# A change to a kernel

A Trainium2 kernel in raw Bass. Each change is traced through the code before it is run; then its result is given, and at the end why.

## The inputs

The reference program's inputs, by name, type and shape:

~~~text
x: float32 [8, 128, 256]
ctx_2048: float32 [8, 128, 256]
mask_SxS2_bc0: bool [128, 128]
mask_BxS2_bk0: bool [8, 128]
g_xattn: float32 [1]
g_ffn: float32 [1]
L0_xattn_Wq: float32 [256, 256]
L0_xattn_bq: float32 [256]
L0_xattn_Wk: float32 [64, 256]
L0_xattn_bk: float32 [64]
L0_xattn_Wv: float32 [64, 256]
L0_xattn_bv: float32 [64]
L0_xattn_Wo: float32 [256, 256]
L0_xattn_bo: float32 [256]
L0_ffn_router_w: float32 [256, 16]
L0_ffn_gate_w: float32 [16, 256, 96]
L0_ffn_up_w: float32 [16, 256, 96]
L0_ffn_down_w: float32 [16, 96, 256]
~~~

## The kernel

This version passes the check below. Parts that the changes do not touch are left out, as marked.

~~~python
import numpy as np
from contextlib import ExitStack
import concourse.bass as bass
from concourse import mybir
P = 128
NB = 8
L = 128
NT = NB * L
D = 256
DC = D // P
HD = 8
G = 8
R = 4
GH = G // 2
QR = GH * HD
NQ = 2
TH = NT // NQ
TPH = NB // NQ
E = 16
F = 96
EPS = 1e-5
# ... lines 22 to 27 stand in the diff
FT = E * F // P
WR = 2
GUC = 2 * DC * P
C_ID, C_G, C_IOTA, C_EPS, C_MH, C_ONE, C_N = 0, 128, 144, 160, 168, 176, 180
# ... lines 32 to 39 left out
def shape_constants():
    c = np.zeros((P, C_N), np.float32)
    p = np.arange(P)[:, None]
# ... lines 43 to 49 stand in the diff
    c[:, C_MH:C_MH + NB] = -0.5
    c[:, C_ONE] = 1.0
    return c
# ... lines 53 to 55 left out
def build(nc, x, ctx_in, m_qk, m_pad, g_x, g_f, Wq, bq, Wk, bk, Wv, bv, Wo, bo, Rw, Gw, Uw, Dw, consts, pick, out):
    es = ExitStack()
    with es:
        def sb(name, shape, dt=F32):
            return es.enter_context(nc.sbuf_tensor(name, shape, dt))
        def sem(name):
            return es.enter_context(nc.semaphore(name))
        cst = sb("cst", [P, C_N])
        ident = cst[:, C_ID:C_ID + P]
        ident_b = sb("ident_b", [P, P], BF16)
        x_sb = sb("x_sb", [P, NB, D])
        xb_sb = sb("xb_sb", [P, NB, D])
        c_sb = sb("c_sb", [P, NB, D])
        xn = sb("xn", [P, NB, D])
        wq_n = sb("wq_n", [P, DC, D])
        wkv_n = sb("wkv_n", [P, D])
        wo_n = sb("wo_n", [P, DC, D])
        NQW, NKW = DC * D, DC * P
        w_t = sb("w_t", [P, FT * P + NT], F32R)
        wq = [w_t[:, i * NQW:(i + 1) * NQW].rearrange("p (c n) -> p c n", c=DC) for i in range(2)]
        wkv = [w_t[:, 2 * NQW + i * NKW:2 * NQW + (i + 1) * NKW].rearrange("p (c n) -> p c n", c=DC) for i in range(2)]
        wo = [sb(f"wo{i}", [P, DC, D], F32R) for i in range(2)]
        rw_n = sb("rw_n", [P, DC, E])
# ... lines 79 to 87 stand in the diff
        kz = sb("kz", [P, KZ, G, L], F32R)
        vT = sb("vT", [P, NT])
        vz = sb("vz", [P, NB, G, VW])
        mqk_u = sb("mqk_u", [P, L], U8)
        pad_u = sb("pad_u", [P, NB * L], U8)
        mqk = sb("mqk", [P, L])
        padf = sb("padf", [P, NB * L])
        cmask = sb("cmask", [P, NB, L], BF16)
        bo_b = sb("bo_b", [P, D])
        gate = sb("gate", [P, 2])
        tg = sb("tg", [P, 2])
        stats = sb("stats", [P, NB, 6])
        mv = sb("mv", [P, NB, 2])
# ... lines 101 to 107 stand in the diff
        an = sb("an", [P, G, R, HD])
        aT = [sb(f"aT{i}", [P, DC, L], F32R) for i in range(2)]
        s16 = vT
# ... lines 111 to 123 left out
        q_flat = q4[:].rearrange("p h r n -> p (h r n)")
# ... lines 125 to 133 left out
        zero = sb("zero", [P, 1])
# ... lines 135 to 143 left out
        d_cst, d_wkv, d_wq, d_wo, d_ctx, d_x, d_b, d_bo, d_mask, d_gate, d_rw, d_pick = (
            sem(n) for n in ("d_cst", "d_wkv", "d_wq", "d_wo", "d_ctx", "d_x", "d_b", "d_bo", "d_mask", "d_gate",
                             "d_rw", "d_pick"))
        d_raw = [sem(f"d_raw{i}") for i in range(WR)]
        d_out = sem("d_out")
        pool_init = sem("pool_init")
        pool_step = sem("pool_step")
        mask_ok = sem("mask_ok")
        xb_ok = sem("xb_ok")
        kz_ok = sem("kz_ok")
        pick_ok = sem("pick_ok")
        var_ok = sem("var_ok")
# ... lines 156 to 164 stand in the diff
        st_done = sem("st_done")
        p_done = sem("p_done")
        pv_done = sem("pv_done")
        o_ok = sem("o_ok")
        masks_f = sem("masks_f")
        rw_ok = sem("rw_ok")
        vec = sem("vec")
        tg_ok = sem("tg_ok")
        dif_ok, e2_ok, c2_ok = sem("dif_ok"), sem("e2_ok"), sem("c2_ok")
        w_ok = sem("w_ok")
        g_done = sem("g_done")
        u_done = sem("u_done")
        u_free = sem("u_free")
        a_ok = sem("a_ok")
# ... lines 179 to 185 stand in the diff
        for b in range(NB):
            if b:
                AT_SLOT["MT", b] = G * b - 3
            AT_SLOT["TO", b, 0] = G * b + 7
            AT_SLOT["TO", b, 1] = G * b + 10
            AT_SLOT["AT", b] = G * b + 12
            AT_SLOT["WO", b] = G * b + 14
            AT_SLOT["YT", b] = G * b + 19
        ROUTE = {0: 48, 1: 77}
        for h, s in ROUTE.items():
            AT_SLOT["SC", h] = s
            AT_SLOT["SN", h] = s + 1
            AT_SLOT["CT", h] = s + 8
        ORDER = [(0, 0), (1, 0), (0, 1), (1, 1)] + [(t, h) for t in range(2, FT) for h in range(NQ)]
        LASTN = {t: max(n for n, (u, _) in enumerate(ORDER) if u == t) for t in range(FT)}
# ... lines 201 to 205 left out
            AT_SLOT["CB", n] = s
        LATER = sorted(AT_SLOT, key=lambda j: AT_SLOT[j])
        LATER += [("CB", n) for n in range(2, len(ORDER))]
# ... lines 209 to 216 stand in the diff
        def before(j):
            same = [k for k in JOBS[:jn[j]] if BANK[k] == BANK[j]]
# ... lines 219 to 224 stand in the diff
            return slice(h * TH, (h + 1) * TH)
        def pieces(t):
            out_, at = [], P * t
# ... lines 228 to 233 left out
        block = es.enter_context(nc.Block())
        @block.sync
        def _(sp):
# ... lines 237 to 244 stand in the diff
            sp.dma_start(c_sb[:, TPH:NB, :], ctx_in[TPH:NB].rearrange("b p d -> p b d")).then_inc(d_ctx, 16)
# ... lines 246 to 251 stand in the diff
                    sp.wait_ge(w_ok, t - WR + 1)
                s = t % WR
                for m, W in enumerate((Gw, Uw)):
                    for e, f0, f1, at in pieces(t):
# ... lines 256 to 261 stand in the diff
            sp.wait_ge(d_out, 16 * (NB // 2))
        raw_count = []
        for t in range(FT):
            raw_count.append(16 * (2 * len(pieces(t)) + 1) + (raw_count[t - WR] if t >= WR else 0))
        @block.gpsimd
        def _(pool):
# ... lines 268 to 271 left out
                pool.wait_ge(pool_step, n_own[0])
            def inverse_deviation(k, t0, n):
                pool.wait_ge(var_ok, k + 1)
# ... lines 275 to 289 stand in the diff
            def separate_keys(b):
                if b >= KZ:
                    pool.wait_ge(st_done, G * (b - KZ + 1))
                s = b % KZ
# ... lines 294 to 309 stand in the diff
            pool.wait_ge(d_bo, 16)
            step(pool.tensor_tensor(bo_b[:], bo_b[:], tg[:, 0:1].to_broadcast([P, D]), ALU.mult))
            pool.wait_ge(d_x, 32)
            pool.tensor_tensor(xb_sb[:], x_sb[:], bo_b[:].unsqueeze(1).to_broadcast([P, NB, D]), ALU.add).then_inc(xb_ok, 1)
            def split_weights(t):
                s = t % WR
                pool.wait_ge(d_raw[s], raw_count[t])
                if t == 0:
                    pool.wait_ge(job_done, jn["kv", 1] + 1)
                if t >= WR:
                    pool.wait_ge(y_done, LASTN[t - WR] + 1)
                gu = raw_gu[:, s]
                pool.tensor_tensor(w_gu[0][:, s], gu, zero[:].unsqueeze(2).unsqueeze(3).to_broadcast([P, 2, DC, P]), ALU.add)
                step(pool.tensor_tensor(w_d[0][:, s], raw_d[:, s], zero[:].to_broadcast([P, D]), ALU.add))
                pool.tensor_tensor(w_gu[1][:, s], gu, w_gu[0][:, s].bitcast(F32), ALU.subtract)
                pool.tensor_tensor(w_d[1][:, s], raw_d[:, s], w_d[0][:, s].bitcast(F32), ALU.subtract).then_inc(w_ok, 1)
# ... lines 326 to 332 stand in the diff
                    pool.memset(rw[1][:].bitcast(F32), 0.0).then_inc(pool_init, 1)
                    pool.wait_ge(job_done, jn["q", 1, 1] + 1)
                    step(pool.memset(w_t[:, 0:FT * P + NT].bitcast(F32), 0.0))
# ... lines 336 to 339 left out
                inverse_deviation(NQ + b, b, 1)
            for t in range(WR, FT):
                split_weights(t)
        @block.scalar
        def _(sc):
# ... lines 345 to 359 stand in the diff
                    ins = nc.scalar.copy(wkv[0], ps[:, 0:NKW].rearrange("p (c n) -> p c n", c=DC))
                elif k == "wq":
                    for c in range(DC):
                        ins = nc.scalar.copy(wq[0][:, c].rearrange("p (r g d) -> p r g d", r=R, g=G),
                                             ps[:, c * D:(c + 1) * D].rearrange("p (g r d) -> p r g d", g=G, r=R))
                elif k == "wo":
                    ins = nc.scalar.copy(wo[0][:], ps[:].rearrange("p (c n) -> p c n", c=DC))
                elif k in ("c", "x"):
# ... lines 368 to 387 stand in the diff
                    ins = nc.scalar.copy(aT[0][:], ps[:, 0:D].rearrange("p (c q) -> p c q", c=DC))
                elif k == "YT":
                    ins = nc.scalar.copy(xT[0][:, :, toks(j[1])], ps[:, 0:D].rearrange("p (c q) -> p c q", c=DC))
# ... lines 391 to 399 stand in the diff
                    sc.wait_ge(job_done, jn["TO", b - 1, hf] + 1)
                nc.scalar.copy(o_sb[:, hf], bank[4 + hf][:]).then_inc(o_ok, 1)
            def silu(n):
                sc.wait_ge(g_done, n + 1)
                if n >= 2:
                    sc.wait_ge(u_free, n - 1)
                nc.scalar.activation(act_g[:, n % 2], bank[0][:], ACT.Silu).then_inc(a_ok, 1)
            for s in range(SLOTS):
                if s < CH:
                    b, i = s // G, s % G
                    sc.wait_ge(st_done, s + 1)
                    if b and i % 4 == 0:
# ... lines 412 to 420 stand in the diff
                    copy_o(s // G - 1, 1)
                for h, at in ROUTE.items():
                    if s == at + 4:
                        sc.wait_ge(dif_ok, h + 1)
                        t = slice(h * TPH, (h + 1) * TPH)
# ... lines 426 to 432 left out
        def _(ve):
# ... lines 434 to 437 left out
            def settle():
                ve.wait_ge(vec, n_own[0])
# ... lines 440 to 446 left out
            def normalise(k, t0, n):
                ve.wait_ge(rstd_ok, k + 1)
                for t in range(t0, t0 + n):
                    ins = nc.vector.tensor_scalar(xn[:, t], x_sb[:, t], mv[:, t, 0:1], rstd[:, t:t + 1],
                                                  ALU.subtract, ALU.mult)
                ins.then_inc(xn_ok, 1)
            def minus(dst, ps, hi):
# ... lines 454 to 463 stand in the diff
                elif k == "wkv":
                    ins = minus(wkv[1], ps[:, 0:NKW].rearrange("p (c n) -> p c n", c=DC), wkv[0])
                elif k == "wq":
                    for c in range(DC):
                        ins = minus(wq[1][:, c].rearrange("p (r g d) -> p r g d", r=R, g=G),
                                    ps[:, c * D:(c + 1) * D].rearrange("p (g r d) -> p r g d", g=G, r=R),
                                    wq[0][:, c].rearrange("p (r g d) -> p r g d", r=R, g=G))
                elif k == "wo":
                    ins = minus(wo[1][:], ps[:].rearrange("p (c n) -> p c n", c=DC), wo[0][:])
                elif k in ("c", "x"):
                    t = cT if k == "c" else xT
                    ins = minus(t[1][:, j[2], half(j[1])], ps[:], t[0][:, j[2], half(j[1])])
                elif k == "kv":
                    s = half(j[1])
                    for hf in range(2):
                        minus_biased(k4[2 * QR:3 * QR, hf, s], ps[QR * hf:QR * (hf + 1), :],
# ... lines 480 to 505 stand in the diff
                    a = an[:, 4 * hf:4 * hf + 4].rearrange("p j r d -> p r j d")
                    ins = nc.vector.tensor_tensor(a, v[:, :, :, 0:HD], rden[:, hf].unsqueeze(3).to_broadcast([P, R, 4, HD]),
                                                  ALU.mult)
                elif k == "AT":
                    ins = minus(aT[1][:], ps[:, 0:D].rearrange("p (c q) -> p c q", c=DC), aT[0][:])
                elif k == "WO":
                    b = j[1]
                    if b == 0:
                        ve.wait_ge(xb_ok, 1)
                    ins = nc.vector.scalar_tensor_tensor(x_sb[:, b], ps[:, 0:D], tg[:, 0:1], xb_sb[:, b], ALU.mult, ALU.add)
                elif k == "YT":
                    s = toks(j[1])
                    ins = minus(xT[1][:, :, s], ps[:, 0:D].rearrange("p (c q) -> p c q", c=DC), xT[0][:, :, s])
                elif k == "SC":
                    ins = nc.vector.tensor_copy(s16[0:E, half(j[1])], ps[0:E, :])
                elif k == "SN":
                    t = slice(j[1] * TPH, (j[1] + 1) * TPH)
                    ins = nc.vector.tensor_copy(sn[:, t], ps[:, 0:TPH * E].rearrange("p (b e) -> p b e", b=TPH))
                elif k == "CT":
# ... lines 525 to 531 stand in the diff
                own(nc.vector.bn_stats(stats[:, t], x_sb[:, t]))
            settle()
# ... lines 534 to 557 stand in the diff
            def row_max(n):
                r, hf = n % G // 2, n % 2
                ve.wait_ge(s_done, n + 1)
                if n >= G:
                    ve.wait_ge(m_parts, n // G)
                nc.vector.tensor_reduce(mneg[:, r, 4 * hf:4 * hf + 4], bank[n % 2][:].rearrange("p (g k) -> p g k", g=4),
                                        X, ALU.max, negate=True).then_inc(max_ok, 1)
            def max_parts(b):
                ve.wait_ge(max_ok, G * (b + 1))
# ... lines 567 to 578 stand in the diff
                    own(nc.vector.max(top[:, t], sn[:, t]))
                settle()
                nc.vector.tensor_tensor(dif[:, t4], top[:, t4, 1], top[:, t4, 0], ALU.subtract).then_inc(dif_ok, 1)
# ... lines 582 to 585 left out
            def two_weights(h):
                t4 = slice(h * TPH, (h + 1) * TPH)
                ve.wait_ge(e2_ok, h + 1)
# ... lines 589 to 592 left out
                own(nc.vector.tensor_scalar(w1[:, t4], w1[:, t4], tg[:, 1:2], None, ALU.mult))
                settle()
                own(nc.vector.tensor_tensor(w2[:, t4], w1[:, t4], e2[:, t4], ALU.mult))
                settle()
            def expert_weights(h):
                t4 = slice(h * TPH, (h + 1) * TPH)
                iota = cst[:, C_IOTA:C_IOTA + E]
                for t in range(h * TPH, (h + 1) * TPH):
                    own(nc.vector.tensor_scalar(cb1[:, t], iota, topf[:, t, 0:1], w1[:, t:t + 1], ALU.is_equal, ALU.mult))
                    own(nc.vector.tensor_scalar(cb2[:, t], iota, topf[:, t, 1:2], w2[:, t:t + 1], ALU.is_equal, ALU.mult))
# ... lines 603 to 607 left out
                nc.vector.tensor_tensor(c2[:, t4, 1], comb[:, t4], c2[:, t4, 0].bitcast(F32), ALU.subtract).then_inc(c2_ok, 1)
            def hidden(n):
                ve.wait_ge(a_ok, n + 1)
                ve.wait_ge(u_done, n + 1)
                if n == 0:
                    ve.wait_ge(pv_done, 2 * NB)
                nc.vector.tensor_tensor(h_su, act_g[:, n % 2], bank[1][:], ALU.mult).then_inc(u_free, 1)
                j = ("CB", n)
                ve.wait_ge(u_free, n + 1)
                ve.wait_ge(job_done, jn[j] + 1)
# ... lines 618 to 624 stand in the diff
                settle()
                nc.vector.tensor_tensor(hl[:, n % 2], h_all, hh[:, n % 2].bitcast(F32), ALU.subtract).then_inc(h_ok, 1)
            for n in range(G):
                row_max(n)
# ... lines 629 to 635 stand in the diff
                    row_max(s + LEAD)
# ... lines 637 to 652 stand in the diff
                for h, at in ROUTE.items():
                    if s == at + 3:
# ... lines 655 to 659 left out
            for n in range(len(CB_SLOT), len(ORDER)):
                hidden(n)
                if n >= len(ORDER) - 1:
                    for y in range(NB // 2):
                        if y % 2 == 0:
                            ve.wait_ge(y_done, len(ORDER) - 1 + y // 2)
                        for t in (2 * y, 2 * y + 1):
                            ins = nc.vector.tensor_tensor(x_sb[:, t], bank[2 + y][:, t % 2 * D:(t % 2 + 1) * D], x_sb[:, t], ALU.add)
                        ins.then_inc(fin_ok, 1)
        @block.tensor
        def _(pe):
            def mm(dst, a, b, start, stop):
                return nc.tensor.matmul(dst, a, b, start=start, stop=stop, skip_group_check=True)
            def three(dst, st, mv_, chunks, first=True):
                terms = [(st[0], mv_[0]), (st[0], mv_[1]), (st[1], mv_[0])]
                last = None
                for c in range(chunks):
                    for k, (a, b) in enumerate(terms):
                        last = mm(dst, a(c), b(c), first and c == 0 and k == 0, c == chunks - 1 and k == 2)
# ... lines 679 to 691 stand in the diff
                        ins = nc.tensor.transpose(ps[:, c * P:(c + 1) * P], wkv_n[:, c * P:(c + 1) * P], ident)
                elif k in ("wq", "wo"):
                    src = wq_n if k == "wq" else wo_n
                    pe.wait_ge(d_wq if k == "wq" else d_wo, 16)
                    for c in range(DC):
                        for o in range(DC):
                            ins = nc.tensor.transpose(ps[:, c * D + o * P:c * D + (o + 1) * P],
                                                      src[:, o, c * P:(c + 1) * P], ident)
                elif k in ("c", "x"):
                    _, h, c = j
# ... lines 702 to 704 left out
                        pe.wait_ge(xn_ok, h + 1)
                    src = c_sb if k == "c" else xn
# ... lines 707 to 739 stand in the diff
                    pe.wait_ge(xn_ok, NQ + j[1] + 1)
# ... lines 741 to 752 stand in the diff
                    pe.wait_ge(c2_ok, j[1] + 1)
                    for t in range(TPH):
                        ins = nc.tensor.transpose(ps[0:2 * E, toks(t)],
# ... lines 756 to 762 stand in the diff
            for j in PHASE_A[:NA - 1]:
                job(j)
            def scores_q(n):
                b, r, hf = n // G, n % G // 2, n % 2
                if n >= 2:
# ... lines 768 to 787 stand in the diff
                    pe.wait_ge(o_ok, 2 * (b - 1) + hf + 1)
                for j in range(4):
                    ins = mm(bank[4 + hf][VW * j:VW * (j + 1), :], vz[:, b, 4 * hf + j], pT[:, hf, j], True, True)
                ins.then_inc(pv_done, 1)
            def up(n):
# ... lines 793 to 799 stand in the diff
                    if n:
                        pe.wait_ge(free, n)
                    three(bank[m][:], [lambda c, i=i: w_gu[i][:, s, m, c] for i in range(2)],
                          [lambda c, i=i: xT[i][:, c, half(h)] for i in range(2)], DC).then_inc(done, 1)
            def down(n):
                t, h = ORDER[n]
                s = t % WR
# ... lines 807 to 810 left out
                for u in range(TPH):
                    ins = three(bank[2 + (h * TPH + u) // 2][:, u % 2 * D:(u % 2 + 1) * D],
                                [lambda c, i=i: (hh, hl)[i][:, n % 2, toks(u)] for i in range(2)],
# ... lines 814 to 825 stand in the diff
                if s + LEAD < CH:
                    scores_q(s + LEAD)
# ... lines 828 to 831 left out
                for j in jobs_at(s):
                    job(j)
# ... lines 834 to 867 left out
~~~

## The check

Each version is built for the chip and then run in the instruction-level simulator with its race detector on. The run must end, and the outputs must be finite and agree with the reference within bounds. A version can fail by a data race, a semaphore race, a deadlock, NaN or inf, wrong values, a read of memory that it has not written, or a refusal by the build. The simulator fills memory that was never written with NaN and refuses most reads of bytes that still belong to an earlier tile.

## Change 1, to the kernel above

~~~diff
--- before.py
+++ after.py
@@ -22,6 +22,7 @@
 BIG = float(2 ** 100)
 SCALE = 1.0 / float(np.sqrt(np.float32(HD)))
 VW = 32
+KR = 3 * QR + 2 * G
 KZ = 3
 LEAD = 12
 CH = NB * G
@@ -43,7 +44,7 @@
     g = np.arange(G)[None, :]
     c[:, C_ID:C_ID + P] = np.eye(P)
     score = (p % QR // HD == g % GH) & (p < 3 * QR)
-    maxima = ((p - 3 * QR) % G == g) & (p >= 3 * QR) & (p < 3 * QR + 2 * G)
+    maxima = ((p - 3 * QR) % G == g) & (p >= 3 * QR) & (p < KR)
     c[:, C_G:C_G + G] = score | maxima
     c[:, C_IOTA:C_IOTA + E] = np.arange(E)
     c[:, C_EPS:C_EPS + NB] = EPS
@@ -79,9 +80,8 @@
         rw = [sb(f"rw{i}", [P, DC, P], F32R) for i in range(2)]
         xT = [sb(f"xT{i}", [P, DC, NT], F32R) for i in range(2)]
         cT = [sb(f"cT{i}", [P, DC, NT], F32R) for i in range(2)]
-        brow = sb("brow", [1, 384])
         NBC = 2 * R + 3
-        bperm = sb("bperm", [1, NBC * P])
+        bperm = sb("bperm", [NBC, P])
         bias = sb("bias", [P, 16])
         q4 = sb("q4", [P, 2, R, NT], F32R)
         k4 = sb("k4", [P, 2, NT], F32R)
@@ -101,7 +101,7 @@
         vare = sb("vare", [P, NB])
         rstd = sb("rstd", [P, NB])
         mneg = sb("mneg", [P, R, G])
-        mt = sb("mt", [P, R, 3 * QR + 2 * G], F32R)
+        mt = sb("mt", [P, R, KR], F32R)
         pT = sb("pT", [P, 2, G // 2, R * L])
         o_sb = sb("o_sb", [P, 2, R * L])
         rden = sb("rden", [P, 2, R, G // 2])
@@ -156,9 +156,11 @@
         rstd_ok = sem("rstd_ok")
         xn_ok = sem("xn_ok")
         brow_ok = sem("brow_ok")
+        d_k4, d_q4 = sem("d_k4"), sem("d_q4")
         job_done = sem("job_done")
         job_hi = sem("job_hi")
         job_lo = sem("job_lo")
+        mt_ok = sem("mt_ok")
         s_done = sem("s_done")
         max_ok = sem("max_ok")
         m_parts = sem("m_parts")
@@ -179,7 +181,7 @@
         h_ok = sem("h_ok")
         y_done = sem("y_done")
         fin_ok = sem("fin_ok")
-        PHASE_A = [("bias",), ("wkv",), ("c", 0, 0), ("c", 0, 1), ("kv", 0), ("wq",), ("x", 0, 0), ("x", 0, 1),
+        PHASE_A = [("wkv",), ("c", 0, 0), ("c", 0, 1), ("wq",), ("x", 0, 0), ("x", 0, 1), ("bias",), ("kv", 0),
                    ("q", 0, 0), ("q", 0, 1), ("MT", 0)]
         AT_SLOT = {("vn", 0): 0, ("c", 1, 0): 1, ("c", 1, 1): 2, ("x", 1, 0): 3, ("x", 1, 1): 4, ("wo",): 6,
                    ("kv", 1): 8, ("q", 1, 0): 9, ("q", 1, 1): 11, ("vn", 1): 16}
@@ -209,8 +211,15 @@
         JOBS = PHASE_A + LATER
         NA = len(PHASE_A)
         jn = {j: n for n, j in enumerate(JOBS)}
-        HI = [j for j in JOBS if j[0] in ("wkv", "wq", "wo", "c", "x", "kv", "q", "AT", "YT")]
-        hn = {j: n for n, j in enumerate(HI)}
+        ALL = (0, 1, 2, 3)
+        hn, count = {}, 0
+        for j in JOBS:
+            if j[0] in ("wkv", "wq", "wo", "c", "x", "kv", "q", "AT", "YT"):
+                hn[j] = count
+                count += 4 if j[0] == "q" else 1
+        ln = {j: n for n, j in enumerate(j for j in JOBS if j[0] != "MT")}
+        def emptied(j):
+            return (mt_ok, j[1] + 1) if j[0] == "MT" else (job_lo, ln[j] + 1)
         BANK = {j: 2 + n % 6 if n < NA - 1 else 6 + n % 2 for n, j in enumerate(JOBS)}
         def jbank(j):
             return bank[BANK[j]]
@@ -219,6 +228,9 @@
             return same[-1] if same else None
         def jobs_at(s):
             return [j for j in LATER if AT_SLOT.get(j) == s]
+        def takes_at(s):
+            return ([(j, (2, 3)) for j in jobs_at(s - 2) if j[0] == "q"] +
+                    [(j, (0, 1) if j[0] == "q" else ALL) for j in jobs_at(s - 1)])
         def toks(t):
             return slice(t * L, (t + 1) * L)
         def half(h):
@@ -237,8 +249,14 @@
             sp.dma_start(x_sb[:, 0:TPH, :], x[0:TPH].rearrange("b p d -> p b d")).then_inc(d_x, 16)
             sp.dma_start(c_sb[:, 0:TPH, :], ctx_in[0:TPH].rearrange("b p d -> p b d")).then_inc(d_ctx, 16)
             sp.dma_start(wq_n[:], Wq.rearrange("(o p) d -> p o d", p=P)).then_inc(d_wq, 16)
-            sp.dma_start(pad_u[:], m_pad.rearrange("(a b) k -> a (b k)", a=1).to_broadcast([P, NB * L])).then_inc(d_mask, 16)
-            sp.dma_start(mqk_u[:], m_qk).then_inc(d_mask, 16)
+            def copy_keys(h):
+                sp.wait_ge(job_hi, hn["kv", h] + 1)
+                sp.dma_start(k4[QR:2 * QR, :, half(h)].bitcast(F32), k4[0:QR, :, half(h)].bitcast(F32)).then_inc(d_k4, 16)
+            def copy_queries(h):
+                for r in range(R):
+                    sp.wait_ge(job_hi, hn["q", h, r // 2] + 2 * (r % 2 + 1))
+                    sp.dma_start(q4[2 * QR:3 * QR, :, r, half(h)].bitcast(F32),
+                                 q4[0:QR, :, r, half(h)].bitcast(F32)).then_inc(d_q4, 16)
             sp.wait_ge(d_x, 16)
             sp.dma_start(x_sb[:, TPH:NB, :], x[TPH:NB].rearrange("b p d -> p b d")).then_inc(d_x, 16)
             sp.wait_ge(d_ctx, 16)
@@ -246,6 +264,8 @@
             sp.dma_start(wo_n[:], Wo.rearrange("(o p) d -> p o d", p=P)).then_inc(d_wo, 16)
             sp.dma_start(rw_n[:], Rw.rearrange("(c p) e -> p c e", p=P)).then_inc(d_rw, 16)
             sp.dma_start(pick_n[:], pick).then_inc(d_pick, 16)
+            copy_keys(0)
+            copy_queries(0)
             sp.wait_ge(job_done, jn["c", 1, 1] + 1)
             for t in range(FT):
                 if t >= WR:
@@ -256,6 +276,9 @@
                         sp.dma_start(raw_gu[:, s, m, :, at:at + f1 - f0],
                                      W[e, :, f0:f1].rearrange("(c p) f -> p c f", p=P)).then_inc(d_raw[s], 16)
                 sp.dma_start(raw_d[:, s], Dw.rearrange("e f d -> (e f) d")[t * P:(t + 1) * P]).then_inc(d_raw[s], 16)
+                if t == WR - 1:
+                    copy_keys(1)
+                    copy_queries(1)
             for y in range(NB // 2):
                 sp.wait_ge(fin_ok, y + 1)
                 sp.dma_start(out[2 * y:2 * y + 2].rearrange("b p d -> p b d"), x_sb[:, 2 * y:2 * y + 2]).then_inc(d_out, 16)
@@ -275,15 +298,12 @@
                 step(pool.tensor_tensor(vare[:, t0:t0 + n], mv[:, t0:t0 + n, 1], cst[:, C_EPS:C_EPS + n], ALU.add))
                 pool.tensor_tensor(rstd[:, t0:t0 + n], vare[:, t0:t0 + n], cst[:, C_MH:C_MH + n],
                                    ALU.pow).then_inc(rstd_ok, 1)
-            pool.memset(q4[:, :, :, half(0)].bitcast(F32), 0.0)
-            pool.memset(bperm[:], 0.0).then_inc(pool_init, 1)
+            pool.memset(k4[:].bitcast(F32), 1.0)
+            pool.memset(zero[:], 0.0).then_inc(pool_init, 1)
+            pool.memset(vz[:], 0.0).then_inc(pool_init, 1)
             pool.wait_ge(d_cst, 16)
             inverse_deviation(0, 0, TPH)
-            pool.memset(k4[:].bitcast(F32), 1.0)
-            pool.memset(zero[:], 0.0).then_inc(pool_init, 1)
-            inverse_deviation(1, TPH, TPH)
-            pool.memset(vz[:], 0.0).then_inc(pool_init, 1)
-            pool.wait_ge(pool_init, 3)
+            pool.wait_ge(pool_init, 2)
             pool.memset(vz[:, :, :, HD:HD + 1], 1.0)
             pool.memset(mt[:].bitcast(F32), 0.0)
             pool.tensor_copy(ident_b[:], ident).then_inc(pool_init, 1)
@@ -294,16 +314,17 @@
                 for hf in range(2):
                     g = slice(GH * hf, GH * (hf + 1))
                     ins = pool.tensor_tensor(
-                        kz[:, s, g],
-                        k4[:, hf, toks(b)].bitcast(F32).unsqueeze(1).to_broadcast([P, GH, L]),
-                        cst[:, C_G + GH * hf:C_G + GH * (hf + 1)].unsqueeze(2).to_broadcast([P, GH, L]), ALU.mult)
+                        kz[0:KR, s, g],
+                        k4[0:KR, hf, toks(b)].bitcast(F32).unsqueeze(1).to_broadcast([KR, GH, L]),
+                        cst[0:KR, C_G + GH * hf:C_G + GH * (hf + 1)].unsqueeze(2).to_broadcast([KR, GH, L]), ALU.mult)
                     ins.then_inc(kz_ok, 1)
-            pool.wait_ge(job_lo, jn["kv", 0] + 1)
-            separate_keys(0)
             pool.wait_ge(masks_f, 2)
             pool.tensor_tensor(cmask[:], padf[:].rearrange("p (b k) -> p b k", b=NB),
                                mqk[:].unsqueeze(1).to_broadcast([P, NB, L]), ALU.add).then_inc(mask_ok, 1)
-            pool.memset(q4[:, :, :, half(1)].bitcast(F32), 0.0).then_inc(pool_init, 1)
+            pool.wait_ge(*emptied(("kv", 0)))
+            pool.wait_ge(d_k4, 16)
+            separate_keys(0)
+            inverse_deviation(1, TPH, TPH)
             separate_keys(1)
             separate_keys(2)
             pool.wait_ge(tg_ok, 1)
@@ -326,7 +347,8 @@
             for b in range(NB):
                 if b + KZ < NB:
                     if b + KZ == TPH:
-                        pool.wait_ge(job_lo, jn["kv", 1] + 1)
+                        pool.wait_ge(*emptied(("kv", 1)))
+                        pool.wait_ge(d_k4, 32)
                     separate_keys(b + KZ)
                 if b == 1:
                     pool.memset(rw[0][:].bitcast(F32), 0.0)
@@ -345,15 +367,18 @@
             sc.dma_start(cst[:], consts).then_inc(d_cst, 16)
             sc.dma_start(wkv_n[0:64, :], Wk).then_inc(d_wkv, 16)
             sc.dma_start(wkv_n[64:128, :], Wv).then_inc(d_wkv, 16)
-            sc.dma_start(brow[0:1, 0:256], bq.rearrange("(a n) -> a n", a=1)).then_inc(d_b, 16)
-            sc.dma_start(brow[0:1, 256:320], bk.rearrange("(a n) -> a n", a=1)).then_inc(d_b, 16)
-            sc.dma_start(brow[0:1, 320:384], bv.rearrange("(a n) -> a n", a=1)).then_inc(d_b, 16)
+            for hf in range(2):
+                sc.dma_start(bperm[hf * R:(hf + 1) * R, 0:QR].rearrange("r (g d) -> r g d", g=GH),
+                             bq.rearrange("(h g r d) -> h r g d", h=2, g=GH, r=R)[hf]).then_inc(d_b, 16)
+            sc.dma_start(bperm[2 * R:2 * R + 2, 0:QR], bk.rearrange("(h n) -> h n", h=2)).then_inc(d_b, 16)
+            sc.dma_start(bperm[NBC - 1:NBC, :].rearrange("a (u n) -> a u n", u=2),
+                         bv.rearrange("(a n) -> a n", a=1).unsqueeze(1).to_broadcast([1, 2, 64])).then_inc(d_b, 16)
             sc.dma_start(gate[:, 0:1], g_x.rearrange("(a n) -> a n", a=1).to_broadcast([P, 1])).then_inc(d_gate, 16)
             sc.dma_start(gate[:, 1:2], g_f.rearrange("(a n) -> a n", a=1).to_broadcast([P, 1])).then_inc(d_gate, 16)
             sc.dma_start(bo_b[:], bo.rearrange("(a n) -> a n", a=1).to_broadcast([P, D])).then_inc(d_bo, 16)
-            sc.wait_ge(d_gate, 32)
-            nc.scalar.activation(tg[:], gate[:], ACT.Tanh).then_inc(tg_ok, 1)
-            def high(j):
+            sc.dma_start(pad_u[:], m_pad.rearrange("(a b) k -> a (b k)", a=1).to_broadcast([P, NB * L])).then_inc(d_mask, 16)
+            sc.dma_start(mqk_u[:], m_qk).then_inc(d_mask, 16)
+            def high(j, parts=ALL):
                 sc.wait_ge(job_done, jn[j] + 1)
                 ps, k = jbank(j), j[0]
                 if k == "wkv":
@@ -368,20 +393,23 @@
                     ins = nc.scalar.copy((cT if k == "c" else xT)[0][:, j[2], half(j[1])], ps[:])
                 elif k == "kv":
                     if j[1] == 0:
-                        sc.wait_ge(pool_init, 2)
+                        sc.wait_ge(pool_init, 1)
                     for hf in range(2):
-                        for row in (0, QR):
-                            ins = nc.scalar.activation(k4[row:row + QR, hf, half(j[1])], ps[QR * hf:QR * (hf + 1), :],
-                                                       ACT.Identity, bias=bias[QR * hf:QR * (hf + 1), 2 * R + hf:2 * R + hf + 1])
+                        ins = nc.scalar.activation(k4[0:QR, hf, half(j[1])], ps[QR * hf:QR * (hf + 1), :],
+                                                   ACT.Identity, bias=bias[QR * hf:QR * (hf + 1), 2 * R + hf:2 * R + hf + 1])
                 elif k == "q":
-                    if j[2] == 0:
-                        sc.wait_ge(pool_init, 1 if j[1] == 0 else 5)
-                    for r2 in range(2):
-                        for hf in range(2):
-                            r, src = 2 * j[2] + r2, 2 * QR * r2 + QR * hf
-                            for row in (0, 2 * QR):
-                                ins = nc.scalar.activation(q4[row:row + QR, hf, r, half(j[1])], ps[src:src + QR, :],
-                                                           ACT.Identity, bias=bias[src:src + QR, 2 * r + hf:2 * r + hf + 1])
+                    for i in parts:
+                        hf, r, src = i % 2, 2 * j[2] + i // 2, QR * i
+                        ins = nc.scalar.activation(q4[0:QR, hf, r, half(j[1])], ps[src:src + QR, :], ACT.Identity,
+                                                   bias=bias[src:src + QR, hf * R + r:hf * R + r + 1])
+                        if i != parts[-1]:
+                            ins.then_inc(job_hi, 1)
+                elif k == "MT":
+                    rows = slice(3 * QR, KR)
+                    src = ps[rows, :].rearrange("p (r q) -> p r q", r=R)
+                    nc.scalar.copy(q4[rows, 0, :, toks(j[1])], src)
+                    nc.scalar.copy(q4[rows, 1, :, toks(j[1])], src).then_inc(mt_ok, 1)
+                    return
                 elif k == "AT":
                     if j[1]:
                         sc.wait_ge(job_done, jn["WO", j[1] - 1] + 1)
@@ -391,9 +419,12 @@
                 ins.then_inc(job_hi, 1)
             for j in PHASE_A:
                 if j == ("kv", 0):
-                    sc.wait_ge(job_lo, jn["bias",] + 1)
+                    sc.wait_ge(d_gate, 32)
+                    nc.scalar.activation(tg[:], gate[:], ACT.Tanh).then_inc(tg_ok, 1)
+                    sc.wait_ge(*emptied(("bias",)))
                 if j in hn:
                     high(j)
+            high(("MT", 0))
             def copy_o(b, hf):
                 sc.wait_ge(pv_done, 2 * b + hf + 1)
                 if b:
@@ -412,9 +443,9 @@
                         sc.wait_ge(pv_done, 2 * (b - 1) + i // 4 + 1)
                     nc.scalar.activation(pT[:, i // 4, i % 4, :], bank[2 + s % 2][:], ACT.Exp,
                                          scale=SCALE).then_inc(p_done, 1)
-                for j in jobs_at(s - 1):
-                    if j in hn:
-                        high(j)
+                for j, parts in takes_at(s):
+                    if j in hn or j[0] == "MT":
+                        high(j, parts)
                 if s % G == 6 and s < CH:
                     copy_o(s // G, 0)
                 if s % G == 1 and G < s < CH + G:
@@ -454,10 +485,10 @@
                 return nc.vector.tensor_tensor(dst, ps, hi.bitcast(F32), ALU.subtract)
             def minus_biased(dst, ps, col, hi):
                 return nc.vector.scalar_tensor_tensor(dst, ps, col, hi.bitcast(F32), ALU.add, ALU.subtract)
-            def take(j):
+            def take(j, parts=ALL):
                 ps, k = jbank(j), j[0]
                 ve.wait_ge(job_done, jn[j] + 1)
-                if j in hn:
+                if j in hn and k != "q":
                     ve.wait_ge(job_hi, hn[j] + 1)
                 if k == "bias":
                     ins = nc.vector.tensor_copy(bias[:, 0:NBC], ps[:, 0:NBC])
@@ -480,26 +511,22 @@
                                      bias[0:QR, 2 * R + hf:2 * R + hf + 1], k4[0:QR, hf, s])
                     ins = nc.vector.tensor_scalar(vT[64:128, s], ps[64:128, :], bias[64:128, NBC - 1:NBC], None, ALU.add)
                 elif k == "vn":
-                    ve.wait_ge(pool_init, 4)
+                    ve.wait_ge(pool_init, 3)
                     ins = nc.vector.tensor_copy(vz[:, j[1] * TPH:(j[1] + 1) * TPH, :, 0:HD],
                                                 ps[:, 0:TPH * 64].rearrange("p (b g d) -> p b g d", b=TPH, g=G))
                 elif k == "q":
-                    s = half(j[1])
-                    for r2 in range(2):
-                        for hf in range(2):
-                            r, src = 2 * j[2] + r2, 2 * QR * r2 + QR * hf
-                            ins = minus_biased(q4[QR:2 * QR, hf, r, s], ps[src:src + QR, :],
-                                               bias[0:QR, 2 * r + hf:2 * r + hf + 1], q4[0:QR, hf, r, s])
-                elif k == "MT":
-                    rows = slice(3 * QR, 3 * QR + 2 * G)
-                    src = ps[rows, :].rearrange("p (r q) -> p r q", r=R)
-                    nc.vector.tensor_copy(q4[rows, 0, :, toks(j[1])], src)
-                    ins = nc.vector.tensor_copy(q4[rows, 1, :, toks(j[1])], src)
+                    for i in parts:
+                        ve.wait_ge(job_hi, hn[j] + i + 1)
+                        hf, r, src = i % 2, 2 * j[2] + i // 2, QR * i
+                        ins = minus_biased(q4[QR:2 * QR, hf, r, half(j[1])], ps[src:src + QR, :],
+                                           bias[0:QR, hf * R + r:hf * R + r + 1], q4[0:QR, hf, r, half(j[1])])
+                    if parts[-1] != ALL[-1]:
+                        return
                 elif k == "TO":
                     _, b, hf = j
                     v = ps[:].rearrange("p (r j c) -> p r j c", r=R, c=VW)
                     if b:
-                        ve.wait_ge(job_lo, jn["TO", b - 1, hf] + 1)
+                        ve.wait_ge(*emptied(("TO", b - 1, hf)))
                         ve.wait_ge(job_done, jn["AT", b - 1] + 1)
                     own(nc.vector.reciprocal(rden[:, hf], v[:, :, :, HD]))
                     settle()
@@ -525,7 +552,7 @@
                     ins = nc.vector.tensor_copy(cwT[0:2 * E, half(j[1])], ps[0:2 * E, :])
                 ins.then_inc(job_lo, 1)
                 if k == "WO":
-                    ve.wait_ge(job_lo, jn[j] + 1)
+                    ve.wait_ge(*emptied(j))
                     statistics(j[1], 1)
             ve.wait_ge(d_x, 16)
             for t in range(TPH):
@@ -534,24 +561,21 @@
             for t in range(TPH):
                 ins = nc.vector.bn_aggr(mv[:, t], stats[:, t])
             ins.then_inc(var_ok, 1)
-            ve.wait_ge(d_b, 48)
-            ve.wait_ge(pool_init, 1)
-            bq_p = bperm[0:1, 0:2 * R * P].rearrange("p (r h u g d) -> p r h u g d", r=R, h=2, u=4, g=GH)
-            bq_n = brow[0:1, 0:D].rearrange("p (h g r d) -> p r h g d", h=2, g=GH, r=R)
-            for hf in range(2):
-                for u in range(4):
-                    nc.vector.tensor_copy(bq_p[:, :, hf, u], bq_n[:, :, hf])
-            nc.vector.tensor_copy(bperm[0:1, 2 * R * P:(2 * R + 2) * P].rearrange("p (h u n) -> p h u n", h=2, u=4),
-                                  brow[0:1, 256:320].rearrange("p (h n) -> p h n", h=2).unsqueeze(2).to_broadcast([1, 2, 4, QR]))
-            nc.vector.tensor_copy(bperm[0:1, NBC * P - 64:NBC * P], brow[0:1, 320:384]).then_inc(brow_ok, 1)
-            for j in PHASE_A[:4]:
-                take(j)
+            take(("wkv",))
             normalise(0, 0, TPH)
-            take(("kv", 0))
+            take(("c", 0, 0))
+            take(("c", 0, 1))
+            take(("wq",))
+            ve.wait_ge(d_b, 64)
+            nc.vector.tensor_copy(bperm[0:2 * R + 2, QR:P].rearrange("p (u n) -> p u n", n=QR),
+                                  bperm[0:2 * R + 2, 0:QR].unsqueeze(1).to_broadcast([2 * R + 2, P // QR - 1, QR])).then_inc(brow_ok, 1)
+            take(("x", 0, 0))
+            take(("x", 0, 1))
+            take(("bias",))
             ve.wait_ge(d_mask, 32)
             nc.vector.tensor_scalar(mqk[:], mqk_u[:], -BIG, None, ALU.mult).then_inc(masks_f, 1)
             nc.vector.tensor_scalar(padf[:], pad_u[:], -BIG, None, ALU.mult).then_inc(masks_f, 1)
-            for j in PHASE_A[5:NA - 1]:
+            for j in PHASE_A[7:NA - 1]:
                 take(j)
             ve.wait_ge(d_x, 32)
             statistics(TPH, TPH)
@@ -567,12 +591,12 @@
                 if b:
                     ve.wait_ge(job_done, jn["MT", b - 1] + 1)
                 else:
-                    ve.wait_ge(pool_init, 4)
+                    ve.wait_ge(pool_init, 3)
                 own(nc.vector.tensor_copy(mt[:, :, 3 * QR:3 * QR + G], mneg[:]))
                 settle()
-                nc.vector.tensor_tensor(mt[:, :, 3 * QR + G:3 * QR + 2 * G], mneg[:], mt[:, :, 3 * QR:3 * QR + G].bitcast(F32), ALU.subtract).then_inc(m_parts, 1)
+                nc.vector.tensor_tensor(mt[:, :, 3 * QR + G:KR], mneg[:], mt[:, :, 3 * QR:3 * QR + G].bitcast(F32), ALU.subtract).then_inc(m_parts, 1)
             def best_two(h):
-                ve.wait_ge(job_lo, jn["SN", h] + 1)
+                ve.wait_ge(*emptied(("SN", h)))
                 tiles = range(h * TPH, (h + 1) * TPH)
                 t4 = slice(h * TPH, (h + 1) * TPH)
                 for t in tiles:
@@ -618,7 +642,7 @@
                 if n:
                     ve.wait_ge(h_ok, n)
                 nc.vector.tensor_tensor(h_all, h_su, jbank(j)[:], ALU.mult).then_inc(job_lo, 1)
-                ve.wait_ge(job_lo, jn[j] + 1)
+                ve.wait_ge(*emptied(j))
                 if n >= 2:
                     ve.wait_ge(y_done, n - 1)
                 own(nc.vector.tensor_copy(hh[:, n % 2], h_all))
@@ -629,7 +653,6 @@
             max_parts(0)
             for n in range(G, LEAD):
                 row_max(n)
-            take(("MT", 0))
             normalise(1, TPH, TPH)
             for s in range(SLOTS):
                 if s + LEAD < CH:
@@ -637,16 +660,16 @@
                     if (s + LEAD) % G == G - 1:
                         max_parts((s + LEAD) // G)
                 if s == 20:
-                    ve.wait_ge(pool_init, 6)
+                    ve.wait_ge(pool_init, 4)
                     ve.wait_ge(d_rw, 16)
                     own(nc.vector.tensor_copy(rw[0][:, :, 0:E], rw_n[:]))
                     settle()
                     nc.vector.tensor_tensor(rw[1][:, :, 0:E], rw_n[:], rw[0][:, :, 0:E].bitcast(F32), ALU.subtract).then_inc(rw_ok, 1)
-                for j in jobs_at(s - 1):
+                for j, parts in takes_at(s):
                     if j[0] == "CB":
                         hidden(j[1])
-                    else:
-                        take(j)
+                    elif j[0] != "MT":
+                        take(j, parts)
                 if s % G == 2 and 2 * G <= s < 2 * G + CH:
                     b = s // G - 2
                     normalise(NQ + b, b, 1)
@@ -679,13 +702,12 @@
                 return last
             def job(j):
                 if before(j) is not None:
-                    pe.wait_ge(job_lo, jn[before(j)] + 1)
+                    pe.wait_ge(*emptied(before(j)))
                 ps, k = jbank(j), j[0]
                 if k == "bias":
                     pe.wait_ge(brow_ok, 1)
                     pe.wait_ge(d_cst, 16)
-                    for i in range(NBC):
-                        ins = mm(ps[:, i:i + 1], bperm[0:1, i * P:(i + 1) * P], cst[0:1, C_ONE:C_ONE + 1], True, True)
+                    ins = nc.tensor.transpose(ps[:, 0:NBC], bperm[:], ident[0:NBC, 0:NBC])
                 elif k == "wkv":
                     pe.wait_ge(d_wkv, 32)
                     for c in range(DC):
@@ -707,33 +729,33 @@
                     for t in range(TPH):
                         ins = nc.tensor.transpose(ps[:, toks(t)], src[:, h * TPH + t, c * P:(c + 1) * P], ident)
                 elif k == "vn":
-                    pe.wait_ge(job_lo, jn["kv", j[1]] + 1)
+                    pe.wait_ge(*emptied(("kv", j[1])))
                     for b in range(TPH):
                         ins = nc.tensor.transpose(ps[:, b * 64:(b + 1) * 64], vT[64:128, toks(j[1] * TPH + b)],
                                                   ident[64:128, 64:128])
                 elif k == "kv":
-                    pe.wait_ge(job_lo, jn["c", j[1], 1] + 1)
+                    pe.wait_ge(*emptied(("c", j[1], 1)))
                     ins = three(ps[:], [lambda c, i=i: wkv[i][:, c] for i in range(2)],
                                 [lambda c, i=i: cT[i][:, c, half(j[1])] for i in range(2)], DC)
                 elif k == "q":
-                    pe.wait_ge(job_lo, jn["x", j[1], 1] + 1)
+                    pe.wait_ge(*emptied(("x", j[1], 1)))
                     ins = three(ps[:], [lambda c, i=i: wq[i][:, c, j[2] * P:(j[2] + 1) * P] for i in range(2)],
                                 [lambda c, i=i: xT[i][:, c, half(j[1])] for i in range(2)], DC)
                 elif k == "MT":
                     pe.wait_ge(m_parts, j[1] + 1)
                     for r in range(R):
-                        ins = nc.tensor.transpose(ps[0:3 * QR + 2 * G, r * L:(r + 1) * L], mt[:, r].bitcast(F32), ident)
+                        ins = nc.tensor.transpose(ps[0:KR, r * L:(r + 1) * L], mt[:, r].bitcast(F32), ident)
                 elif k == "TO":
                     pe.wait_ge(o_ok, 2 * j[1] + j[2] + 1)
                     for r in range(R):
                         ins = nc.tensor.transpose(ps[:, r * P:(r + 1) * P], o_sb[:, j[2], r * L:(r + 1) * L], ident)
                 elif k == "AT":
-                    pe.wait_ge(job_lo, jn["TO", j[1], 1] + 1)
+                    pe.wait_ge(*emptied(("TO", j[1], 1)))
                     a = an[:].rearrange("p g r d -> p (g r d)")
                     for c in range(DC):
                         ins = nc.tensor.transpose(ps[:, c * L:(c + 1) * L], a[:, c * P:(c + 1) * P], ident)
                 elif k == "WO":
-                    pe.wait_ge(job_lo, jn["AT", j[1]] + 1)
+                    pe.wait_ge(*emptied(("AT", j[1])))
                     ins = three(ps[:, 0:D], [lambda c, i=i: aT[i][:, c] for i in range(2)],
                                 [lambda c, i=i: wo[i][:, c] for i in range(2)], DC)
                 elif k == "YT":
@@ -741,12 +763,12 @@
                     for c in range(DC):
                         ins = nc.tensor.transpose(ps[:, c * L:(c + 1) * L], xn[:, j[1], c * P:(c + 1) * P], ident)
                 elif k == "SC":
-                    pe.wait_ge(job_lo, jn["YT", (j[1] + 1) * TPH - 1] + 1)
+                    pe.wait_ge(*emptied(("YT", (j[1] + 1) * TPH - 1)))
                     pe.wait_ge(rw_ok, 1)
                     ins = three(ps[:], [lambda c, i=i: rw[i][:, c] for i in range(2)],
                                 [lambda c, i=i: xT[i][:, c, half(j[1])] for i in range(2)], DC)
                 elif k == "SN":
-                    pe.wait_ge(job_lo, jn["SC", j[1]] + 1)
+                    pe.wait_ge(*emptied(("SC", j[1])))
                     for t in range(TPH):
                         ins = nc.tensor.transpose(ps[:, t * E:(t + 1) * E], s16[0:E, toks(j[1] * TPH + t)], ident[0:E, 0:E])
                 elif k == "CT":
@@ -756,7 +778,7 @@
                                                   c2[:, j[1] * TPH + t].rearrange("p a e -> p (a e)").bitcast(F32), ident)
                 elif k == "CB":
                     t, h = ORDER[j[1]]
-                    pe.wait_ge(job_lo, jn["CT", h] + 1)
+                    pe.wait_ge(*emptied(("CT", h)))
                     pe.wait_ge(pick_ok, 1)
                     ins = mm(ps[:], pick_r[:, t * P:(t + 1) * P], cwT[:, half(h)], True, True)
                 ins.then_inc(job_done, 1)
@@ -768,20 +790,21 @@
                     pe.wait_ge(max_ok, n - 1)
                 if n % G == 0:
                     pe.wait_ge(kz_ok, 2 * (b + 1))
-                if n == TPH * G:
-                    pe.wait_ge(job_lo, jn["q", 1, 1] + 1)
+                if b % TPH == 0 and hf == 0:
+                    pe.wait_ge(*emptied(("q", b // TPH, r // 2)))
+                    pe.wait_ge(d_q4, 16 * (R * (b // TPH) + r + 1))
                 s, g4, ps = b % KZ, slice(4 * hf, 4 * hf + 4), bank[n % 2]
-                mm(ps[:], q4[:, hf, r, toks(b)], kz[:, s, g4].rearrange("p g k -> p (g k)"), True, False)
+                mm(ps[:], q4[0:3 * QR, hf, r, toks(b)], kz[0:3 * QR, s, g4].rearrange("p g k -> p (g k)"), True, False)
                 mm(ps[:], ident_b[:], cmask[:, b].unsqueeze(1).to_broadcast([P, 4, L]), False, True).then_inc(s_done, 1)
             def scores_k(n):
                 b, g = n // G, n % G
                 if n >= 2:
                     pe.wait_ge(p_done, n - 1)
                 if g == 0:
-                    pe.wait_ge(job_lo, jn["MT", b] + 1)
+                    pe.wait_ge(*emptied(("MT", b)))
                 s, ps = b % KZ, bank[2 + n % 2][:].rearrange("p (r q) -> p r q", r=R)
                 mm(ps, cmask[:, b], ident_b[:].unsqueeze(1).to_broadcast([P, R, L]), True, False)
-                mm(ps, kz[:, s, g], q4[:, g // GH, :, toks(b)], False, True).then_inc(st_done, 1)
+                mm(ps, kz[0:KR, s, g], q4[0:KR, g // GH, :, toks(b)], False, True).then_inc(st_done, 1)
             def weigh_values(b, hf):
                 pe.wait_ge(p_done, G * b + 4 * hf + 4)
                 if b:
@@ -793,7 +816,7 @@
                 t, h = ORDER[n]
                 s = t % WR
                 pe.wait_ge(w_ok, t + 1)
-                pe.wait_ge(job_lo, jn["YT", (h + 1) * TPH - 1] + 1)
+                pe.wait_ge(*emptied(("YT", (h + 1) * TPH - 1)))
                 if n == 0:
                     pe.wait_ge(max_ok, CH)
                 for m, done, free in ((0, g_done, a_ok), (1, u_done, u_free)):
@@ -814,12 +837,11 @@
                                 [lambda c, i=i: w_d[i][:, s] for i in range(2)], 1, first=(t == 0 and u % 2 == 0))
                 ins.then_inc(y_done, 1)
             pe.wait_ge(mask_ok, 1)
-            pe.wait_ge(pool_init, 4)
+            pe.wait_ge(pool_init, 3)
             for n in range(LEAD):
-                if n % GH == 0 and n < G:
-                    pe.wait_ge(job_lo, jn["q", 0, n // GH] + 1)
                 scores_q(n)
-            job(("MT", 0))
+                if n == G + 1:
+                    job(("MT", 0))
             for s in range(SLOTS):
                 if s < CH:
                     scores_k(s)
~~~

### Trace

1. Hunks in order.
- `KR = 3*32+16 = 112` is new; the `maxima` mask uses it.
- `brow` goes; `bperm` becomes `[11, P]`; `mt` keeps width 112.
- New semaphores: `d_k4`, `d_q4`, `mt_ok`.
- `PHASE_A` is reordered: `bias` and `kv 0` follow `x`.
- `hn` gives a `q` job four counts; `ln` skips MT; `emptied` picks `mt_ok` or `job_lo`.
- `takes_at` splits later `q` jobs over two slots.
- SP gains `copy_keys` and `copy_queries`; the mask loads move to ACT.
- Pool loses the `q4` and `bperm` memsets, is reordered, and works on `kz[0:KR]`.
- ACT loads biases straight into `bperm`, copies each `k`/`q` high part once, and takes MT.
- DVE builds the bias copies with one op, takes `q` by parts and no longer takes MT.
- PE transposes the bias, waits through `emptied`, waits on `d_q4`, and narrows the score operands.

2. Bias. Two `bq` loads, one `bk` and one `bv` give 64 on `d_b`, and DVE waits `d_b, 64`. Rows 0..9 are widened from columns 0:32 to 32:128. Row 10 is filled entirely by its DMA. The transpose reads `bperm[:]` `[11,128]` after `brow_ok`, which follows the `d_b` wait. Column `hf*R+r` is read by ACT and DVE, and `2R+hf` is 8 or 9, so the layout agrees. Closed.

3. Are unwritten `q4` rows read now that its memsets are gone? Rows 0:32 come from ACT, 32:64 from DVE, 64:96 from `copy_queries`, 96:112 from MT. `scores_q` reads `q4[0:3 * QR]`, rows 0..95; `scores_k` reads `q4[0:KR]` after `emptied(("MT", b))`. Rows 112..127 are read by neither. For `kz[0:KR]`, `k4` rows 96:112 keep the 1.0 memset. Row products are hi·hi, lo·hi and hi·lo, as required. No hole.

4. `pool_init` counts. Increments are now zero=1, vz=2, ident_b=3, rw=4. ACT `kv 0` waits 1, which follows the `k4` memset; `vn`, `max_parts(0)` and PE wait 3; DVE at s=20 waits 4. Before the rw memset Pool needs `separate_keys(4)`, with `st_done` 16 and `d_k4` 32. Both are reachable before slot 20. Counts match.

5. Phase A banks: wkv 2, c 3 and 4, wq 5, x 6 and 7, bias 2, kv 3, q 4 and 5, MT 6. Could `scores_k(0)` on bank 2 overtake a DVE reader, since MT now reports through ACT? `scores_q(0)` already made PE wait `emptied(("q", 0, 0))`, and its `job_lo` follows bias and kv 0 in DVE order. Closed.

6. `job_hi` counts: wkv 1, c 2 and 3, wq 4, x 5 and 6, kv 7, q00 8..11, q01 12..15. In `high`, parts (0,1) give one increment inside the loop and one at the end, parts (2,3) likewise; total four. DVE part `i` waits `hn[j] + i + 1`. While DVE reads quadrant `i`, ACT may read quadrant `i+1` of the same bank; the Trainium skill's PSUM page says different quadrants of one bank may be accessed together.

7. Split order. `q 1 0` is at slot 9: parts (0,1) at s=10, (2,3) at s=11 ahead of TO 0 1. `q 1 1` is at slot 11: s=12, then s=13 ahead of AT 0. Thus `job_lo` and `job_hi` grow in JOBS order. PE's `q 1 1` uses bank 6 after `q 1 0` and waits for the DVE take at s=11; that take needs `scores_q(23)` and `scores_k(11)`, both issued by PE before the job. MT 2 at slot 13 waits the s=13 take in the same manner. No cycle.

8. Is there a startup cycle? Pool's `inverse_deviation(1, ...)` needs `var_ok` 2 from `statistics(TPH, TPH)`, which DVE runs before `row_max`. Then `separate_keys(1)` allows `scores_q(8)`. Scores 9 needs `max_ok` 8. `job(("MT", 0))` needs `m_parts` 1 after rows 0..7, and ACT's `high(("MT", 0))` follows. All advance.

9. `d_k4`. `copy_keys(0)` waits `job_hi` 7 and raises it to 16; Pool waits 16. Could the second copy's increments reach that wait? The second needs kv 1, which PE issues in slot 8, after `kz_ok` 2, hence after Pool passed the wait. Ordered. Pool's second wait is for 32, the full total.

10. `d_q4`. The writer is `for r in range(R): sp.wait_ge(job_hi, ...); sp.dma_start(...).then_inc(d_q4, 16)`. For h=0 the waits are `job_hi` 9, 11, 13, 15. These show ACT's progress only; none is on `d_q4`. So the r=1 copy may be issued while r=0 is in flight, and with ACT ahead all four may be in flight.

11. The reader is `pe.wait_ge(d_q4, 16 * (R * (b // TPH) + r + 1))`: 16 at n=0, 32 at n=2, 48 at n=4, 64 at n=6. Can 16 be reached with copy r=0 unfinished? Each copy adds 16 as separate engine increments. The Trainium skill's DMA page warns that two in-flight DMAs sharing one semaphore can satisfy a partial wait together, and that same-queue completion is not FIFO. For instance 15 counts from r=0 plus one from r=1 make 16 while part of rows 64:96 for r=0 is missing.

12. Does another line order them? PE n=0 also waits `emptied(("q", 0, 0))`, which is DVE work and says nothing about a DMA's landing. `kz_ok` 2 covers the key copy only. SP has no wait for PE or for `d_q4` between the copies. The neighbouring `x_sb` loads put `sp.wait_ge(d_x, 16)` between two DMAs that are awaited separately; here that ordering is missing. Only the 64 wait covers all of h=0.

13. The last group: h=1 waits are 80, 96, 112, 128 at n=32, 34, 36, 38. The four copies are again mutually unordered, so 80, 96 and 112 are ambiguous. The same fault recurs.

14. Remaining: the `mt_ok` waits have one ACT source and rise in b order. The mask loads are awaited at 32, their full total. Some left-out lines may carry other waits, but the loop issuing the copies is printed whole.

15. The ambiguity of steps 10 to 13 is present in the program on every schedule: a `d_q4` wait can be met by increments of different DMAs. A stale read by the matmul is its possible consequence. Other changed synchronisation closes, so the forecast is a report from the race detector on the semaphore.

Verdict before the run: it fails with a semaphore race (chance of passing: 10 in 100).

### Result

The version failed with a semaphore race.

~~~text
SemaphoreRace: PE (I-1733) waits for semaphore $126 d_q4 >= 16, which can be met by SP (I-65) (incremented it to 16) and also by SP (I-69) (incremented it to 48): on hardware the wait may pass after either.
~~~

## Trying a fix

Steps 10 and 11 already found this fault: PE's `d_q4` >= 16 is meant for I-65 (to 16), yet I-69 (to 48) can also supply counts. Each `r` needs its own semaphore. One each keeps the four copies overlapping, which an SP wait between them would forbid.

~~~diff
--- before.py
+++ after.py
@@ -157,5 +157,5 @@
         xn_ok = sem("xn_ok")
         brow_ok = sem("brow_ok")
-        d_k4, d_q4 = sem("d_k4"), sem("d_q4")
+        d_k4, d_q4 = sem("d_k4"), [sem(f"d_q4{r}") for r in range(R)]
         job_done = sem("job_done")
         job_hi = sem("job_hi")
@@ -257,5 +257,5 @@
                     sp.wait_ge(job_hi, hn["q", h, r // 2] + 2 * (r % 2 + 1))
                     sp.dma_start(q4[2 * QR:3 * QR, :, r, half(h)].bitcast(F32),
-                                 q4[0:QR, :, r, half(h)].bitcast(F32)).then_inc(d_q4, 16)
+                                 q4[0:QR, :, r, half(h)].bitcast(F32)).then_inc(d_q4[r], 16)
             sp.wait_ge(d_x, 16)
             sp.dma_start(x_sb[:, TPH:NB, :], x[TPH:NB].rearrange("b p d -> p b d")).then_inc(d_x, 16)
@@ -793,5 +793,5 @@
                 if b % TPH == 0 and hf == 0:
                     pe.wait_ge(*emptied(("q", b // TPH, r // 2)))
-                    pe.wait_ge(d_q4, 16 * (R * (b // TPH) + r + 1))
+                    pe.wait_ge(d_q4[r], 16 * (b // TPH + 1))
                 s, g4, ps = b % KZ, slice(4 * hf, 4 * hf + 4), bank[n % 2]
                 mm(ps[:], q4[0:3 * QR, hf, r, toks(b)], kz[0:3 * QR, s, g4].rearrange("p g k -> p (g k)"), True, False)
~~~

Each `d_q4[r]` receives one copy per half. The wait for 16 stands before slot 9 in PE's order, and the second copy needs `q 1 0` or `q 1 1`, so its increments follow that wait; 32 is the full total. Three more semaphores should fit. The remaining risk is a fault hidden behind this one, such as ACT and DVE sharing a bank during the split `q` take. Chance of passing: 84 in 100.

The patched version passed the check.

The run confirms that the waits on `d_q4[r]` close the reported race, and that neither the three added semaphores nor the split `q` take brings a fault in this check; the patched version was not run on a chip. The patch cures the fault and keeps the four copies of a half free to overlap. `d_k4` needs no mending, since its second copy follows Pool's first wait.

## Why change 1 failed

The Trainium skill's DMA page gives the rule: only a DMA's full count means that its data has landed, and DMAs in flight together on one semaphore can between them meet a wait for less than the sum of their counts. Separate semaphores are one cure and not the only one: a wait for that whole sum is safe too, as DVE's wait for 64 on `d_b` is. Before the change ACT wrote rows 64 to 95 of `q4` itself, and PE's waits on `job_lo` covered them. A chip would be at risk too (not run): the matmul could read those rows before all have landed.

The trace in hindsight. The trace's forecast was right. Steps 10 and 11 decided it, and step 12 found no other ordering. The result settles the wait for 16. The message says nothing of the partial waits for 32 and 48, or of 80, 96 and 112 in step 13; those follow from the same code, and the patched version has none of them: its wait for 16 counts one copy, and its wait for 32 is a full total. Step 11 illustrates the overlap with `r=1`; the same reasoning covers the later copy that the message cites.

To carry over. When a change issues several DMAs on one semaphore and waits for partial totals, check that each later DMA that the partial total does not count is issued only after the earlier ones' full count was awaited, or after the partial wait itself has passed. A wait on the producer of the DMA's source does not by itself give that order.
